# One shared stage order replaced by a separate order of pieces for each engine in the software-pipelined macaron kernel

A Trainium2 kernel in raw Bass, reviewed for correctness before it was run.

## The reference

~~~python
import numpy as np
import jax
import jax.numpy as jnp
def _softmax(x, axis=-1):
    return jax.nn.softmax(x, axis=axis)
def _gelu(x):
    return jax.nn.gelu(x, approximate=True)
def _silu(x):
    return jax.nn.silu(x)
def _sigmoid(x):
    return jax.nn.sigmoid(x)
def _layernorm(x, axis=-1, eps=1e-05):
    m = jnp.mean(x, axis=axis, keepdims=True)
    v = jnp.var(x, axis=axis, keepdims=True)
    return (x - m) / jnp.sqrt(v + eps)
def _scatter_add(tgt, idx, src, axis=0):
    return tgt.at[idx].add(src)
def _segment_sum(src, seg, n):
    return jax.ops.segment_sum(src, seg, n)
kernel_name = 'mk_macaron_d1_jaxref_r4_6484c9'
def setup_inputs(seed: int=0):
    np.random.seed(seed)
    _w = jnp.asarray
    def _L0_attn_setup():
        import jax, jax.numpy as jnp
        import numpy as np
        BATCH, L, DM, N, R = (2, 512, 256, 16, 64)
        DT_MIN, DT_MAX = (0.001, 0.1)
        key = jax.random.key(seed)
        ks = jax.random.split(key, 6)
        x = jax.random.normal(ks[0], (BATCH, L, DM), jnp.float32)
        W_in = jax.random.normal(ks[1], (DM, 2 * N), jnp.float32) / np.sqrt(DM)
        b_in = jnp.zeros((2 * N,), jnp.float32)
        W_dt1 = jax.random.normal(ks[2], (DM, R), jnp.float32) / np.sqrt(DM)
        b_dt1 = jnp.zeros((R,), jnp.float32)
        dt_std = R ** (-0.5)
        W_dt2 = jax.random.uniform(ks[3], (R, DM), jnp.float32, minval=-dt_std, maxval=dt_std)
        u = jax.random.uniform(ks[4], (DM,), jnp.float32)
        dt0 = jnp.exp(u * (np.log(DT_MAX) - np.log(DT_MIN)) + np.log(DT_MIN))
        b_dt2 = dt0 + jnp.log(-jnp.expm1(-dt0))
        A_row = -(1.0 + jnp.arange(N, dtype=jnp.float32))
        A = jnp.tile(A_row[None, None, None, :], (1, 1, DM, 1))
        D = jnp.ones((DM,), jnp.float32)
        return {'x': x, 'W_in': W_in, 'b_in': b_in, 'W_dt1': W_dt1, 'b_dt1': b_dt1, 'W_dt2': W_dt2, 'b_dt2': b_dt2, 'A': A, 'D': D}
    _L0_attn_in = _L0_attn_setup()
    def _L0_ffn_setup():
        import jax, jax.numpy as jnp
        import numpy as np
        BLOCK = 16
        _GRID = jnp.array([0.0, 0.5, 1.0, 1.5, 2.0, 3.0, 4.0, 6.0], dtype=jnp.float32)
        _MID = jnp.array([0.25, 0.75, 1.25, 1.75, 2.5, 3.5, 5.0], dtype=jnp.float32)
        def fp4_quant_dequant(x):
            shape = x.shape
            xb = x.reshape(shape[:-1] + (shape[-1] // BLOCK, BLOCK))
            scale = jnp.max(jnp.abs(xb), axis=-1, keepdims=True) / 6.0
            scale = jnp.maximum(scale, jnp.float32(1e-12))
            xn = xb / scale
            idx = jnp.searchsorted(_MID, jnp.abs(xn))
            q = _GRID[idx] * jnp.sign(xn) * scale
            return q.reshape(shape)
        def fp4_linear(x, w):
            xq = fp4_quant_dequant(x)
            wq = fp4_quant_dequant(w)
            return jnp.einsum('bsk,nk->bsn', xq, wq)
        key = jax.random.key(seed)
        k1, k2, k3, k4 = jax.random.split(key, 4)
        H, I = (256, 704)
        x = jax.random.normal(k1, (4, 1024, H), dtype=jnp.float32)
        w_gate = jax.random.normal(k2, (I, H), dtype=jnp.float32) * 0.02
        w_up = jax.random.normal(k3, (I, H), dtype=jnp.float32) * 0.02
        w_down = jax.random.normal(k4, (H, I), dtype=jnp.float32) * 0.02
        return {'x': x, 'w_gate': w_gate, 'w_up': w_up, 'w_down': w_down}
    _L0_ffn_in = _L0_ffn_setup()
    _d = {'L0_attn_x': _L0_attn_in['x'], 'L0_attn_W_in': _L0_attn_in['W_in'], 'L0_attn_b_in': _L0_attn_in['b_in'], 'L0_attn_W_dt1': _L0_attn_in['W_dt1'], 'L0_attn_b_dt1': _L0_attn_in['b_dt1'], 'L0_attn_W_dt2': _L0_attn_in['W_dt2'], 'L0_attn_b_dt2': _L0_attn_in['b_dt2'], 'L0_attn_A': _L0_attn_in['A'], 'L0_attn_D': _L0_attn_in['D'], 'L0_ffn_w_gate': _L0_ffn_in['w_gate'], 'L0_ffn_w_up': _L0_ffn_in['w_up'], 'L0_ffn_w_down': _L0_ffn_in['w_down']}
    _x0 = _d['L0_attn_x']
    _d['L0_attn_x'] = jax.random.normal(jax.random.fold_in(jax.random.key(seed), 1), (32, 512, 256), dtype=_x0.dtype)
    del _x0
    return _d
def reference(L0_attn_x, L0_attn_W_in, L0_attn_b_in, L0_attn_W_dt1, L0_attn_b_dt1, L0_attn_W_dt2, L0_attn_b_dt2, L0_attn_A, L0_attn_D, L0_ffn_w_gate, L0_ffn_w_up, L0_ffn_w_down):
    def _L0_attn_ref(x, W_in, b_in, W_dt1, b_dt1, W_dt2, b_dt2, A, D):
        import jax, jax.numpy as jnp
        import numpy as np
        BATCH, L, DM, N, R = (2, 512, 256, 16, 64)
        DT_MIN, DT_MAX = (0.001, 0.1)
        BC = x @ W_in + b_in
        Bm, Cm = (BC[..., :N], BC[..., N:])
        dt = jax.nn.softplus((x @ W_dt1 + b_dt1) @ W_dt2 + b_dt2)
        dt = jnp.clip(dt, 1e-07, 1000000.0)
        tmp = A * dt[..., None]
        A_bar = jnp.exp(tmp)
        B_barX = jnp.expm1(tmp) / tmp * dt[..., None] * Bm[:, :, None, :] * x[..., None]
        def combine(e1, e2):
            a1, b1 = e1
            a2, b2 = e2
            return (a1 * a2, a2 * b1 + b2)
        _, h = jax.lax.associative_scan(combine, (A_bar, B_barX), axis=1)
        return jnp.sum(h * Cm[:, :, None, :], axis=-1) + D * x
    def _L0_ffn_ref(x, w_gate, w_up, w_down):
        import jax, jax.numpy as jnp
        import numpy as np
        BLOCK = 16
        _GRID = jnp.array([0.0, 0.5, 1.0, 1.5, 2.0, 3.0, 4.0, 6.0], dtype=jnp.float32)
        _MID = jnp.array([0.25, 0.75, 1.25, 1.75, 2.5, 3.5, 5.0], dtype=jnp.float32)
        def fp4_quant_dequant(x):
            shape = x.shape
            xb = x.reshape(shape[:-1] + (shape[-1] // BLOCK, BLOCK))
            scale = jnp.max(jnp.abs(xb), axis=-1, keepdims=True) / 6.0
            scale = jnp.maximum(scale, jnp.float32(1e-12))
            xn = xb / scale
            idx = jnp.searchsorted(_MID, jnp.abs(xn))
            q = _GRID[idx] * jnp.sign(xn) * scale
            return q.reshape(shape)
        def fp4_linear(x, w):
            xq = fp4_quant_dequant(x)
            wq = fp4_quant_dequant(w)
            return jnp.einsum('bsk,nk->bsn', xq, wq)
        gate = fp4_linear(x, w_gate)
        y = fp4_linear(x, w_up)
        h = jax.nn.silu(gate) * y
        return fp4_linear(h, w_down)
    x = L0_attn_x
    x = x + 0.5 * _L0_ffn_ref(_layernorm(x, axis=-1), L0_ffn_w_gate, L0_ffn_w_up, L0_ffn_w_down)
    x = x + _L0_attn_ref(_layernorm(x, axis=-1), L0_attn_W_in, L0_attn_b_in, L0_attn_W_dt1, L0_attn_b_dt1, L0_attn_W_dt2, L0_attn_b_dt2, L0_attn_A, L0_attn_D)
    x = x + 0.5 * _L0_ffn_ref(_layernorm(x, axis=-1), L0_ffn_w_gate, L0_ffn_w_up, L0_ffn_w_down)
    return x
_drawn_inputs = setup_inputs
def setup_inputs(seed=0):
    import zlib
    import numpy as np
    out = dict(_drawn_inputs(seed))
    spreads = {'L0_attn_b_in': (0.0, 0.718), 'L0_attn_b_dt1': (0.0, 0.8), 'L0_attn_D': (1.0, 0.2)}
    factors = {'L0_ffn_w_gate': 2.718}
    for name, (base, spread) in spreads.items():
        noise = np.random.default_rng([zlib.crc32(name.encode()), seed]).standard_normal(out[name].shape)
        drawn = base * np.exp(spread * noise) if base else spread * noise
        out[name] = jnp.asarray(drawn.astype(out[name].dtype))
    for name, factor in factors.items():
        out[name] = (out[name] * factor).astype(out[name].dtype)
    return out
~~~

## The kernel before

This version passed the check below.

Parts that the change does not touch are left out, as marked.

~~~python
from contextlib import ExitStack
import concourse.bass as bass
from concourse import mybir
ALU = mybir.AluOpType
ACT = mybir.ActivationFunctionType
AX = mybir.AxisListType
F32 = mybir.dt.float32
F16 = mybir.dt.float16
BF16 = mybir.dt.bfloat16
I32 = mybir.dt.int32
P = 128
BLOCK = 16
LN_EPS = 1e-5
MIN_SCALE = 1e-12
EXP_MASK = 0x7F800000
ONE_EXP = 2.0 ** 23
MAGIC = 1.5 * 2.0 ** 22
TIE_DOWN = 1.0 - 2.0 ** -22
BC_PARTS = 3
X_UP = 2.0 ** 11
S_UP = 11
ORDER = """
    A.gu0 A.gu1 S.ln A.gu2 A.hid0 C.ln A.gu3 S.proj A.hid1 A.hid2 A.hid3 A.gu4 A.qh0 A.mh0 C.qx S.dt A.hid4
    S.bc A.gu5 S.r0 A.hid5 A.qp0 S.u0 S.u1 S.r1 S.g0 A.gu6 S.w0 S.w1 S.g1 S.w2 S.u2 C.mx S.w3 A.gu7 S.p0
    A.hid6 S.r2 S.w4 A.ht0 S.g2 S.u3 C.tx0 S.g3 A.hid7 C.qy S.w5 A.ht1 S.p1 S.u4 S.r3 A.qh1 S.u5 S.g4 S.g5
    S.u6 C.tx1 S.r4 A.dn0 S.w6 C.gu0 S.w7 A.mh1 S.p2 S.u7 S.g6 S.g7 S.w8 C.hid0 S.u8 C.gu1 S.w9 C.gu2 S.p3
    C.hid1 S.u9 S.g8 S.r5 S.r6 S.w10 S.g9 C.gu3 A.qp1 S.w11 A.res0 C.hid2 S.u10 S.p4 S.u11 S.w12 A.dn1 S.w13
    S.g10 S.r7 S.g11 S.p5 S.w14 S.u12 C.hid3 S.g12 A.ht2 C.gu4 S.u13 C.qh0 C.hid4 A.res1 A.ht3 S.u14 C.gu5
    S.g13 S.w15 S.r8 S.p6 C.mh0 C.hid5 S.u15 S.w16 S.g14 S.g15 A.dn2 S.u16 S.w17 S.r9 S.p7 S.g16 S.r10 S.u17
    S.w18 A.res2 S.w19 S.g17 S.p8 S.u18 C.qp0 S.w20 S.r11 S.u19 S.g18 S.g19 S.u20 C.gu6 S.w21 S.p9 S.w22 S.u21
    C.gu7 S.g20 S.g21 C.hid6 S.u22 S.w23 C.ht0 S.r12 S.p10 A.dn3 C.hid7 C.ht1 C.qh1 S.w24 S.w25 S.u23 S.g22
    C.dn0 A.res3 S.u24 C.mh1 S.r13 S.g23 S.p11 S.u25 S.w26 S.g24 S.r14 C.res0 S.w27 C.dn1 S.g25 N.ln S.w28
    C.ht2 S.r15 S.u26 S.p12 S.w29 S.u27 C.qp1 C.res1 S.g26 S.g27 S.u28 C.ht3 N.qx S.g28 C.dn2 S.w30 N.mx S.u29
    S.p13 S.w31 S.u30 C.res2 S.g29 C.dn3 S.p14 N.tx0 N.qy S.u31 S.g30 N.tx1 S.g31 S.p15 C.res3 S.y
"""
def order(stages):
    pieces = []
    for word in ORDER.split():
        stage, piece = word.split(".")
        name = piece.rstrip("0123456789")
        if stage in stages:
            pieces.append((stage, name, int(piece[len(name):] or 0)))
    return pieces
class Count:
    def __init__(self, sem, per_unit):
        self.sem, self.per_unit = sem, per_unit
    def at(self, unit, n):
        return unit * self.per_unit + n
def first(unit):
    return isinstance(unit, int) and unit == 0
def macaron_program(nc, x, W_in, b_in, W_dt1, b_dt1, W_dt2, b_dt2, A, D, w_gate, w_up, w_down, out):
    NSEQ, L, DM = x.shape
    F = w_gate.shape[0]
    N = A.shape[3]
    R = W_dt1.shape[1]
    K3 = BC_PARTS * N
    FH = F // 2
    T = L // P
    G = DM // P
    XB_ = DM // BLOCK
    HB = F // BLOCK
    FC = -(-F // P)
    WR = 2 * HB
    NR = F // WR
    assert DM == 2 * P and L == 512 and F % WR == 0 and FH <= 512 and T == 4
    ctx = ExitStack()
    with ctx:
        def sb(name, shape, dt=F32):
            return ctx.enter_context(nc.sbuf_tensor(name, shape, dt))
        def psum(name, shape, dt=F32):
            return ctx.enter_context(nc.psum_tensor(name, shape, dt))
        def count(name, per_unit=0):
            return Count(ctx.enter_context(nc.semaphore(name)), per_unit)
        gu_ps = psum("gu_ps", [P, 2, 512])
        tr_ps = psum("tr_ps", [P, 8, P], F16)
        dn_ps = psum("dn_ps", [P, 512])
        y_ps = psum("y_ps", [P, G, L])
        w_ps = psum("w_ps", [P, L])
        rep_ps = psum("rep_ps", [P, L])
        ident = sb("ident", [P, P])
        ident16 = sb("ident16", [P, P], F16)
        ones = sb("ones", [P, P])
        minus_half = sb("minus_half", [P, T])
        wgu = sb("wgu", [P, G, 2, 2 * F], F16)
        wd = sb("wd", [P, 2, FC, DM], F16)
        w_max = sb("w_max", [P, 3])
        w_top = sb("w_top", [P, 3])
        w_exp = sb("w_exp", [P, 3])
        w_up_by = sb("w_up_by", [P, 3])
        w_back = sb("w_back", [P, 3])
# ... lines 91 to 96 left out
        W_B = sb("W_B", [P, G, N])
# ... lines 98 to 135 left out
        grid = sb("grid", [P, 2 * F], F16)
        qx = sb("qx", [P, 2, T, DM], F16)
        qh = sb("qh", [P, 2, T, FC * P], F16)
        qxT = sb("qxT", [P, T // 2, 8, P], F16)
# ... lines 140 to 155 left out
        soft = sb("soft", [P, G, L])
        dt = sb("dt", [P, G, L])
        bx = sb("bx", [P, 2, T, DM])
        decay = sb("decay", [P, 2, G, L])
# ... lines 160 to 219 left out
        W_STEPS = 20
# ... lines 221 to 238 left out
        def _(sp):
# ... lines 240 to 272 left out
            load(2, 1)
            with sp.Fori(2, NSEQ - 1) as it:
                load(it + 1, it * 2 - 2)
                store(it - 2, it * 2 - 1)
            store(NSEQ - 3, 2 * NSEQ - 3)
            store(NSEQ - 2, 2 * NSEQ - 2)
            store(NSEQ - 1, 2 * NSEQ - 1)
            sp.wait_ge(stored.sem, stored.at(NSEQ - 1, 16))
        @block.gpsimd
        def _(pool):
            g = nc.gpsimd
            g.memset(ones[:], 1.0).then_inc(pool_const.sem, 1)
            g.memset(minus_half[:], -0.5).then_inc(pool_const.sem, 1)
            g.memset(qh[:], 0.0).then_inc(pool_const.sem, 1)
            g.memset(wd[:], 0.0).then_inc(pool_const.sem, 1)
            g.memset(w_max[:], 0.0).then_inc(pool_const.sem, 1)
            pool.wait_ge(pool_const.sem, 1)
            g.affine_select(out=ident[:], in_=ones[:], compare_op=ALU.is_equal, fill=0.0, base=0,
                            pattern=[[-1, P]], channel_multiplier=1).then_inc(pool_const.sem, 1)
            for m in range(3):
                pool.wait_ge(w_step.sem, W_STEPS * m + 4)
                g.partition_all_reduce(w_top[:, m:m + 1], w_max[:, m:m + 1], P,
                                       bass.bass_isa.ReduceOp.max).then_inc(w_all.sem, 1)
            def norm(unit, var, neg, rstd, nmr, ln, done, xhat):
                pool.wait_ge(ln.sem, ln.at(unit, 10))
                if not first(unit):
                    pool.wait_ge(xhat.sem, xhat.at(unit - 1, T))
                g.tensor_tensor(rstd[:], var[:], minus_half[:], ALU.pow).then_inc(done.sem, 1)
                pool.wait_ge(done.sem, done.at(unit, 1))
                g.tensor_tensor(nmr[:], neg[:], rstd[:], ALU.mult).then_inc(done.sem, 1)
            def start(seq):
                pool.wait_ge(s_xhat.sem, s_xhat.at(seq, T))
                if not first(seq):
                    pool.wait_ge(y_done.sem, y_done.at(seq - 1, G))
                g.tensor_tensor(x_s[:], s_xh[:], D_rep[:].unsqueeze(1).broadcast_to([P, T, DM]),
                                ALU.mult).then_inc(s_start.sem, 1)
                pool.wait_ge(s_start.sem, s_start.at(seq, 1))
                g.tensor_tensor(x_s[:], x_s[:], x_a[:], ALU.add).then_inc(s_start.sem, 1)
            def round_to_grid(q, step, at, done, k, parts, vals, magics, grids):
                for i, cols in enumerate(parts):
                    pool.wait_ge(step.sem, step.at(q, at + i))
                    g.tensor_tensor(vals[:, cols], vals[:, cols], magics[:, cols], ALU.add).then_inc(done.sem, 1)
                for i, cols in enumerate(parts):
                    pool.wait_ge(done.sem, done.at(q, 4 * k + 1 + i))
                    g.tensor_tensor(grids[:, cols], vals[:, cols], magics[:, cols],
                                    ALU.subtract).then_inc(done.sem, 1)
            def body(it, pieces, pass_a, pass_c, pass_n):
                unit = {"A": pass_a, "C": pass_c, "N": pass_n, "S": it - 1}
                for stage, step, k in pieces:
                    if step == "ln" and stage == "S":
                        norm(unit["S"], s_var, s_neg, s_rstd, s_nmr, s_ln, s_norm, s_xhat)
                    elif step == "ln":
                        norm(unit[stage], f_var, f_neg, f_rstd, f_nmr, f_ln, f_norm, f_xhat)
                    elif step == "proj":
                        start(unit["S"])
                    elif step == "mx":
                        halves = [slice(0, T // 2 * DM), slice(T // 2 * DM, T * DM)]
                        round_to_grid(unit[stage], qx_step, 12, grid_x, 0, halves, x_val, x_magic, x_grid)
                    elif step == "mh":
                        tiles = [slice(t * F, (t + 1) * F) for t in range(2)]
                        round_to_grid(unit[stage], qh_step, 18 * k + 12, grid_h, k, tiles, val, magic, grid)
            body(-1, order("N"), None, None, 0)
            body(0, order("AN"), 0, None, 1)
            body(1, order("ASN"), 1, None, 2)
            with pool.Fori(2, NSEQ - 1) as it:
                body(it, order("ASCN"), it * 2 - 2, it * 2 - 1, it * 2)
            body(NSEQ - 1, order("ASC"), 2 * NSEQ - 4, 2 * NSEQ - 3, None)
            body(NSEQ, order("SC"), None, 2 * NSEQ - 2, None)
            body(NSEQ + 1, order("C"), None, 2 * NSEQ - 1, None)
        @block.vector
        def _(dve):
            v = nc.vector
            def blocks(t, nb, inner):
                return t.rearrange("p (t i b) -> p t i b" if not inner else "p (t i b) -> p t b i", i=BLOCK, b=nb)
            def over_positions(t, nb, groups):
                r = t.rearrange("p (t b) -> p t b", b=nb).unsqueeze(2)
                return r.broadcast_to([t.shape[0], groups, BLOCK, nb])
            def to_exponent(step, rows, parts, nb, source, base, recips, vals, magics):
                def cols(t, part):
                    return t[0:rows, (part[0] - parts[0][0]) * nb * BLOCK:(part[1] - parts[0][0]) * nb * BLOCK]
                dve.wait_ge(step.sem, base)
                for k, part in enumerate(parts):
                    v.tensor_tensor(blocks(cols(vals, part), nb, False), source(part),
                                    over_positions(recips[0:rows, part[0] * nb:part[1] * nb], nb, part[1] - part[0]),
                                    ALU.mult).then_inc(step.sem, 1)
                for k, part in enumerate(parts):
                    dve.wait_ge(step.sem, base + 1 + k)
                    v.tensor_scalar(cols(magics, part).bitcast(I32), cols(vals, part).bitcast(I32), EXP_MASK, None,
                                    ALU.bitwise_and).then_inc(step.sem, 1)
            dve.wait_ge(pool_const.sem, 6)
            v.tensor_copy(ident16[:], ident[:]).then_inc(dve_const.sem, 1)
            v.tensor_tensor(is_row[:], ident[0:K3, 0:N], ident[0:K3, N:2 * N], ALU.add).then_inc(dve_const.sem, 1)
            dve.wait_ge(dve_const.sem, 2)
            v.tensor_tensor(is_row[:], is_row[:], ident[0:K3, 2 * N:3 * N], ALU.add).then_inc(dve_const.sem, 1)
            dve.wait_ge(dve_const.sem, 3)
            v.tensor_copy(pick_row[:], is_row[:].unsqueeze(2).broadcast_to([K3, N, P])).then_inc(dve_const.sem, 1)
            dve.wait_ge(consts_in.sem, (7 + 2 * BC_PARTS + G) * 16)
            v.reciprocal(inv_A[:], A_sb[:]).then_inc(dve_const.sem, 1)
            dve.wait_ge(dve_const.sem, 5)
            for gi in range(G):
                for n in range(N):
                    v.tensor_scalar(diag_A[:, gi, n, :], ident[:], inv_A[:, gi, n:n + 1], None,
                                    ALU.mult).then_inc(dve_const.sem, 1)
            w_val, w_magic = (t[:].rearrange("p a g l -> p (a g l)") for t in (state, decay))
            w_grid = c_state[:].rearrange("p a g l -> p (a g l)").bitcast(F16)
            for m, (rows, groups, nb) in enumerate(mats):
                base = W_STEPS * m
                src = matrix(m)
                parts = [(0, groups // 2), (groups // 2, groups)]
                ns = groups * nb
                natural = src.rearrange("p (t b i) -> p t i b", i=BLOCK, b=nb)
                dve.wait_ge(w_in[m].sem, 16 * [2 * NR, 2 * NR, 1][m])
                v.tensor_reduce(amax[0:rows, 0:ns], src.rearrange("p (t b i) -> p (t b) i", i=BLOCK, b=nb), AX.X,
                                ALU.max, apply_absolute_value=True).then_inc(w_step.sem, 1)
                dve.wait_ge(w_step.sem, base + 1)
                v.tensor_scalar(scale[0:rows, 0:ns], amax[0:rows, 0:ns], 1.0 / 6.0, MIN_SCALE, ALU.mult,
                                ALU.max).then_inc(w_step.sem, 1)
                dve.wait_ge(w_step.sem, base + 2)
                v.reciprocal(recip[0:rows, 0:ns], scale[0:rows, 0:ns]).then_inc(w_step.sem, 1)
                v.tensor_reduce(w_max[0:rows, m:m + 1], scale[0:rows, 0:ns], AX.X, ALU.max).then_inc(w_step.sem, 1)
                dve.wait_ge(w_step.sem, base + 3)
# ... lines 394 to 427 left out
                for u, (mu, c, cuts, dst, k) in enumerate(units):
                    if mu != m:
                        continue
                    for i, (a, w) in enumerate(cuts):
                        n = sum(len(units[j][2]) for j in range(u)) + i + 1
                        dve.wait_ge(w_hi.sem, w_hi.at(0, n))
                        v.scalar_tensor_tensor(dst[i][:, 1], gu_flat[0:k, a:a + w],
                                               w_up_by[0:k, m:m + 1], dst[i][:, 0], ALU.mult,
                                               ALU.subtract).then_inc(w_lo.sem, 1)
            def stats(unit, src, st, mv, var, neg, ln, norm):
                for t in range(T):
                    v.bn_stats(st[:, t, :], src[:, t, :]).then_inc(ln.sem, 1)
                if not first(unit):
                    dve.wait_ge(norm.sem, norm.at(unit - 1, 2))
                dve.wait_ge(ln.sem, ln.at(unit, T))
                dve.sem_inc(waited.sem, 1)
                for t in range(T):
                    v.bn_aggr(mv[:, t, :], st[:, t, :]).then_inc(ln.sem, 1)
                dve.wait_ge(ln.sem, ln.at(unit, 2 * T))
                v.tensor_scalar(var[:], mv[:, :, 1], LN_EPS, None, ALU.add).then_inc(ln.sem, 1)
                v.tensor_scalar(neg[:], mv[:, :, 0], -1.0, None, ALU.mult).then_inc(ln.sem, 1)
            x_halves = [(0, T // 2), (T // 2, T)]
            def finish_magic(step, base, parts, magics):
# ... lines 451 to 475 left out
            def parts_of_x(q):
# ... lines 477 to 479 left out
                for k, (a, b) in enumerate(x_halves):
                    dve.wait_ge(grid_x.sem, grid_x.at(q, 3 + k))
                    for part, s in ((0, x_scale_hi), (1, x_scale_lo)):
                        v.tensor_tensor(qx[:, part, a:b, :].rearrange("p t (i b) -> p t i b", b=nb),
                                        blocks(x_grid[:, a * nb * BLOCK:b * nb * BLOCK], nb, False),
                                        over_positions(s[:, a * nb:b * nb], nb, b - a),
# ... lines 486 to 564 left out
            def make_dt(seq):
                dve.wait_ge(soft_step.sem, soft_step.at(seq, 4 * G))
                v.tensor_tensor(dt[:], dt[:], soft[:], ALU.add).then_inc(dt_ready.sem, 1)
                dve.wait_ge(dt_ready.sem, dt_ready.at(seq, 1))
                v.tensor_scalar(dt[:], dt[:], 1e-7, 1e6, ALU.max, ALU.min).then_inc(dt_ready.sem, 1)
            def drive_of(seq, m):
                n, gi = m // G, m % G
# ... lines 572 to 592 left out
            def take_y(seq, pass_c):
                if pass_c is not None:
                    dve.wait_ge(ffn_done.sem, ffn_done.at(pass_c, T))
                dve.wait_ge(y_added.sem, y_added.at(seq, G * N))
                dve.wait_ge(s_start.sem, s_start.at(seq, 2))
                for b in range(G):
                    v.tensor_tensor(x_c[:, 2 * b:2 * b + 2, :], x_s[:, 2 * b:2 * b + 2, :],
                                    y_ps[:, b, :].rearrange("p (t d) -> p t d", d=DM), ALU.add).then_inc(y_done.sem, 1)
            def body(it, pieces, pass_a, pass_c, pass_n):
                q = {"A": pass_a, "C": pass_c, "N": pass_n}
                src = {"A": x_in, "C": x_c, "N": x_in}
                dst = {"A": x_a, "C": x_out}
                seq = it - 1
                for stage, step, k in pieces:
                    if step == "ln" and stage == "S":
                        a_before = 0 if isinstance(it, int) and it == 1 else it * 2 - 4
                        dve.wait_ge(ffn_done.sem, ffn_done.at(a_before, T))
                        stats(seq, x_a, s_stats, s_mv, s_var, s_neg, s_ln, s_norm)
                    elif step == "ln":
                        if stage == "N":
                            dve.wait_ge(x_loaded.sem, x_loaded.at(it + 1, 16))
                        else:
                            dve.wait_ge(y_done.sem, y_done.at(it - 2, G))
                        stats(q[stage], src[stage], f_stats, f_mv, f_var, f_neg, f_ln, f_norm)
                    elif step == "dt":
                        make_dt(seq)
                    elif step == "bc":
                        take_B(seq)
                        split_C(seq)
                    elif step == "u":
                        drive_of(seq, k)
                    elif step == "g":
                        state_of(seq, k)
                    elif step == "p":
                        times_c(seq, k)
                    elif step == "y":
                        take_y(seq, pass_c)
                    elif step == "qx":
                        exponents_of_x(q[stage])
                    elif step == "qy":
                        parts_of_x(q[stage])
                    elif step == "hid":
                        hidden(q[stage], k)
                    elif step == "qh":
                        exponents_of_h(q[stage], k, row_back[:, "AC".index(stage)])
                    elif step == "qp":
                        parts_of_h(q[stage], k)
                    elif step == "res":
                        if stage == "C" and k == 0:
                            if not first(it - 2):
                                dve.wait_ge(stored.sem, stored.at(it - 2 - 1, 16))
                        ffn_residual(q[stage], k, src[stage], dst[stage], row_back[:, "AC".index(stage)])
            body(-1, order("N"), None, None, 0)
            body(0, order("AN"), 0, None, 1)
            body(1, order("ASN"), 1, None, 2)
            dve.wait_ge(ffn_done.sem, ffn_done.at(1, T))
            with dve.Fori(2, NSEQ - 1) as it:
                body(it, order("ASCN"), it * 2 - 2, it * 2 - 1, it * 2)
            body(NSEQ - 1, order("ASC"), 2 * NSEQ - 4, 2 * NSEQ - 3, None)
            body(NSEQ, order("SC"), None, 2 * NSEQ - 2, None)
            body(NSEQ + 1, order("C"), None, 2 * NSEQ - 1, None)
        @block.scalar
        def _(act):
            a = nc.scalar
            for u, (m, c, cuts, dst, k) in enumerate(units):
                act.wait_ge(w_tr.sem, w_tr.at(0, u + 1))
                act.wait_ge(w_step.sem, W_STEPS * (m + 1))
                for i, (c0, w) in enumerate(cuts):
                    a.activation(dst[i][:, 0], gu_flat[0:k, c0:c0 + w], ACT.Copy,
                                 scale=w_up_by[0:k, m:m + 1]).then_inc(w_hi.sem, 1)
            def normalise(unit, src, rstd, nmr, xh, norm, xhat):
                act.wait_ge(norm.sem, norm.at(unit, 2))
                for t in range(T):
                    a.activation(xh[:, t, :], src[:, t, :], ACT.Identity, bias=nmr[:, t:t + 1],
                                 scale=rstd[:, t:t + 1]).then_inc(xhat.sem, 1)
            def take_x(q, pair):
                act.wait_ge(tx_full.sem, tx_full.at(q, pair + 1))
                if not first(q):
                    act.wait_ge(gu_ready.sem, gu_ready.at(q - 1, 8 * pair + 8))
                a.copy(qxT[:, pair], x_bank(pair)).then_inc(tx_out.sem, 1)
            def take_h(q, t):
                if t >= 2:
                    act.wait_ge(dn_ready.sem, dn_ready.at(q, t - 1))
                else:
                    if not first(q):
                        act.wait_ge(dn_ready.sem, dn_ready.at(q - 1, T + t - 1))
                for part in range(2):
                    act.wait_ge(tr_full.sem, tr_full.at(q, 2 * t + part + 1))
                    a.copy(qhT[:, t % 2, part * FC:(part + 1) * FC], tr_ps[:, 0:FC]).then_inc(tr_out.sem, 1)
            def silu(q, k):
                act.wait_ge(gu_ready.sem, gu_ready.at(q, 2 * k + 1))
                if k >= 2:
                    act.wait_ge(hid_ready.sem, hid_ready.at(q, k - 1))
                else:
                    if not first(q):
                        act.wait_ge(hid_ready.sem, hid_ready.at(q - 1, 2 * T - 1 + k))
                a.activation(gate[:, k % 2 * FH:(k % 2 + 1) * FH], gu_ps[:, 0, 0:FH], ACT.Silu,
                             scale=w_back[:, 0:1]).then_inc(silu_ready.sem, 1)
            def project(seq):
                if not first(seq):
                    act.wait_ge(B_ps.sem, B_ps.at(seq - 1, 1))
                for gi in range(G):
                    act.wait_ge(xT_ps.sem, xT_ps.at(seq, gi + 1))
                    a.copy(xT[:, gi, :], y_ps[:, gi, :]).then_inc(xT_ready.sem, 1)
                act.wait_ge(r_ps.sem, r_ps.at(seq, 1))
                a.activation(rT[:], y_ps[0:R, 0, :], ACT.Identity, bias=b_dt1_sb[:]).then_inc(r_ready.sem, 1)
                act.wait_ge(C_ps.sem, C_ps.at(seq, 1))
                a.activation(C_ch[:], rep_ps[0:K3, :], ACT.Identity, bias=b_C3[:]).then_inc(C_ready.sem, 1)
                if not first(seq):
                    act.wait_ge(dt_ready.sem, dt_ready.at(seq - 1, 2))
                for gi in range(G):
                    act.wait_ge(z_ps.sem, z_ps.at(seq, gi + 1))
                    a.activation(soft[:, gi, :], y_ps[:, gi, :], ACT.Abs,
                                 bias=b_dt2_sb[:, gi:gi + 1]).then_inc(soft_step.sem, 1)
                if not first(seq):
                    act.wait_ge(decay_ready.sem, decay_ready.at(seq - 1, G * N))
                for gi in range(G):
                    a.activation(dt[:, gi, :], y_ps[:, gi, :], ACT.Relu,
                                 bias=b_dt2_sb[:, gi:gi + 1]).then_inc(soft_step.sem, 1)
                act.wait_ge(soft_step.sem, soft_step.at(seq, G))
                for gi in range(G):
                    a.activation(soft[:, gi, :], soft[:, gi, :], ACT.Exp, scale=-1.0).then_inc(soft_step.sem, 1)
                act.wait_ge(soft_step.sem, soft_step.at(seq, 3 * G))
                for gi in range(G):
                    a.activation(soft[:, gi, :], soft[:, gi, :], ACT.Ln, bias=1.0).then_inc(soft_step.sem, 1)
            def bx_and_decay(seq, n):
                if n == 0:
                    act.wait_ge(B_ready.sem, B_ready.at(seq, 1))
                    act.wait_ge(dt_ready.sem, dt_ready.at(seq, 2))
                if n >= 2:
                    act.wait_ge(w_ready.sem, w_ready.at(seq, G * (n - 1)))
                else:
                    if not first(seq):
                        act.wait_ge(w_ready.sem, w_ready.at(seq - 1, G * (N - 1 + n)))
                for t in range(T):
                    last = a.activation(bx[:, n % 2, t, :], s_xh[:, t, :], ACT.Copy, scale=B_tok[:, t, n:n + 1])
                last.then_inc(bx_ready.sem, 1)
                for gi in range(G):
                    if n >= 2:
                        act.wait_ge(state_ready.sem, state_ready.at(seq, G * (n - 2) + gi + 1))
                    a.activation(decay[:, n % 2, gi, :], dt[:, gi, :], ACT.Exp,
                                 scale=A_sb[:, gi, n:n + 1]).then_inc(decay_ready.sem, 1)
            def body(it, pieces, pass_a, pass_c, pass_n):
                q = {"A": pass_a, "C": pass_c, "N": pass_n}
                src = {"A": x_in, "C": x_c, "N": x_in}
                for stage, step, k in pieces:
                    if step == "ln" and stage == "S":
                        if not first(it - 1):
                            act.wait_ge(xT_ps.sem, xT_ps.at(it - 1 - 1, G))
                            act.wait_ge(s_start.sem, s_start.at(it - 1 - 1, 1))
                            act.wait_ge(bx_ready.sem, bx_ready.at(it - 1 - 1, N))
                        normalise(it - 1, x_a, s_rstd, s_nmr, s_xh, s_norm, s_xhat)
                    elif step == "ln":
                        if not first(q[stage]):
                            act.wait_ge(qx_ready.sem, qx_ready.at(q[stage] - 1, 4))
                        normalise(q[stage], src[stage], f_rstd, f_nmr, f_xh, f_norm, f_xhat)
                    elif step == "proj":
                        project(it - 1)
                    elif step == "r":
                        bx_and_decay(it - 1, k)
                    elif step == "tx":
                        take_x(q[stage], k)
                    elif step == "gu":
                        silu(q[stage], k)
                    elif step == "ht":
                        take_h(q[stage], k)
            body(-1, order("N"), None, None, 0)
            body(0, order("AN"), 0, None, 1)
            body(1, order("ASN"), 1, None, 2)
            with act.Fori(2, NSEQ - 1) as it:
                body(it, order("ASCN"), it * 2 - 2, it * 2 - 1, it * 2)
            body(NSEQ - 1, order("ASC"), 2 * NSEQ - 4, 2 * NSEQ - 3, None)
            body(NSEQ, order("SC"), None, 2 * NSEQ - 2, None)
            body(NSEQ + 1, order("C"), None, 2 * NSEQ - 1, None)
        @block.tensor
        def _(pe):
            te = nc.tensor
            pe.wait_ge(pool_const.sem, 6)
            cuts_before = 0
            for u, (m, c, cuts, dst, k) in enumerate(units):
                rows, groups, nb = mats[m]
                pe.wait_ge(w_step.sem, W_STEPS * m + 17)
                if u:
                    pe.wait_ge(w_lo.sem, w_lo.at(0, cuts_before))
                cuts_before += len(cuts)
                width = nb * BLOCK
                for r in range(groups):
                    col = r * rows if r < bank_rows or m == 2 else 512 + (r - bank_rows) * rows
                    last = te.transpose(gu_flat[0:k, col:col + rows],
                                        matrix(m)[:, r * width + c * P:r * width + c * P + k],
                                        ident[0:rows, 0:rows])
                last.then_inc(w_tr.sem, 1)
            pe.wait_ge(dve_const.sem, 5 + G * N)
            pe.wait_ge(w_lo.sem, w_lo.at(0, cuts_before))
            def tr_free(q, n):
                if n:
                    pe.wait_ge(tr_out.sem, tr_out.at(q, n))
                else:
                    if not first(q):
                        pe.wait_ge(tr_out.sem, tr_out.at(q - 1, tr_out.per_unit))
            def transpose_x(q, pair):
                pe.wait_ge(qx_ready.sem, qx_ready.at(q, 2 * pair + 2))
                if not first(q):
                    pe.wait_ge(hid_ready.sem, hid_ready.at(q - 1, 2 * T))
                for t in range(2):
                    for part in range(2):
                        for c in range(G):
                            last = te.transpose(x_bank(pair)[:, 4 * t + 2 * part + c],
                                                qx[:, part, 2 * pair + t, c * P:(c + 1) * P], ident16[:])
                last.then_inc(tx_full.sem, 1)
            def transpose_h(q, t):
                pe.wait_ge(qh_ready.sem, qh_ready.at(q, 2 * t + 2))
                for part in range(2):
                    tr_free(q, 2 * t + part)
                    for c in range(FC):
                        last = te.transpose(tr_ps[:, c], qh[:, part, t, c * P:(c + 1) * P], ident16[:])
                    last.then_inc(tr_full.sem, 1)
            PARTS = ((0, 0), (0, 1), (1, 0))
            def gate_up(q, k):
                t = k // 2
                for m in range(2):
                    if k == 0:
                        pe.wait_ge(tx_out.sem, tx_out.at(q, 2))
                    elif m == 0:
                        pe.wait_ge(silu_ready.sem, silu_ready.at(q, k))
                    else:
# ... lines 819 to 862 left out
                                         W_B[:, gi, :], start=gi == 0, stop=gi == G - 1)
                last.then_inc(B_ps.sem, 1)
                pe.wait_ge(r_ready.sem, r_ready.at(seq, 1))
                for gi in range(G):
                    te.matmul(y_ps[:, gi, :], W_dt2_sb[:, gi * P:(gi + 1) * P], rT[:], start=True,
                              stop=True).then_inc(z_ps.sem, 1)
            def to_channels(seq, m):
                n, gi = m // G, m % G
                pe.wait_ge(bx_ready.sem, bx_ready.at(seq, n + 1))
                if m:
                    pe.wait_ge(drive_ready.sem, drive_ready.at(seq, m))
                for t in range(T):
                    last = te.transpose(w_ps[:, t * P:(t + 1) * P], bx[:, n % 2, t, gi * P:(gi + 1) * P], ident[:])
                last.then_inc(w_ready.sem, 1)
            def repeat_c(seq, n):
                if n:
                    pe.wait_ge(c_state_ready.sem, c_state_ready.at(seq, G * n))
                else:
                    pe.wait_ge(C_step.sem, C_step.at(seq, 5))
                te.matmul(rep_ps[:], pick_row[:, n, :], C_parts[:], start=True, stop=True).then_inc(rep_full.sem, 1)
            def add_y(seq, n):
                if n == 0:
                    pe.wait_ge(soft_step.sem, soft_step.at(seq, 2 * G))
                for gi in range(G):
                    pe.wait_ge(c_state_ready.sem, c_state_ready.at(seq, G * n + gi + 1))
                    for t in range(T):
                        col = t % 2 * DM + gi * P
                        last = te.matmul(y_ps[:, t // 2, col:col + P], c_state[:, n % 2, gi, t * P:(t + 1) * P],
                                         diag_A[:, gi, n, :], start=(n, gi, t % 2) == (0, 0, 0),
                                         stop=(n, gi, t % 2) == (N - 1, G - 1, 1))
                    last.then_inc(y_added.sem, 1)
            def body(it, pieces, pass_a, pass_c, pass_n):
                q = {"A": pass_a, "C": pass_c, "N": pass_n}
                for stage, step, k in pieces:
                    if step == "proj":
                        project(it - 1)
                    elif step == "w":
                        if k == 0:
                            repeat_c(it - 1, 0)
                        to_channels(it - 1, k)
                    elif step == "p":
                        add_y(it - 1, k)
                        if k + 1 < N:
                            repeat_c(it - 1, k + 1)
                    elif step == "tx":
                        transpose_x(q[stage], k)
                    elif step == "gu":
                        gate_up(q[stage], k)
                    elif step == "ht":
                        transpose_h(q[stage], k)
                    elif step == "dn":
                        down(q[stage], k)
            body(-1, order("N"), None, None, 0)
            body(0, order("AN"), 0, None, 1)
            body(1, order("ASN"), 1, None, 2)
            with pe.Fori(2, NSEQ - 1) as it:
                body(it, order("ASCN"), it * 2 - 2, it * 2 - 1, it * 2)
            body(NSEQ - 1, order("ASC"), 2 * NSEQ - 4, 2 * NSEQ - 3, None)
            body(NSEQ, order("SC"), None, 2 * NSEQ - 2, None)
            body(NSEQ + 1, order("C"), None, 2 * NSEQ - 1, None)
_INS = ["L0_attn_x", "L0_attn_W_in", "L0_attn_b_in", "L0_attn_W_dt1", "L0_attn_b_dt1", "L0_attn_W_dt2",
        "L0_attn_b_dt2", "L0_attn_A", "L0_attn_D", "L0_ffn_w_gate", "L0_ffn_w_up", "L0_ffn_w_down"]
def kernel(**inputs):
    import numpy as _np
    import concourse.bacc as _bacc
    from concourse import mybir as _mybir
    from concourse.bass_utils import run_bass_kernel_spmd as _run
    nc = _bacc.Bacc("TRN2", target_bir_lowering=False, num_devices=1)
    arrays, args = {}, []
    for name in _INS:
        a = _np.ascontiguousarray(inputs[name])
        arrays[f"in_{name}"] = a
        args.append(nc.dram_tensor(f"in_{name}", a.shape, _mybir.dt.from_np(a.dtype), kind="ExternalInput").ap())
    shape = arrays["in_L0_attn_x"].shape
    args.append(nc.dram_tensor("out_0", shape, _mybir.dt.float32, kind="ExternalOutput").ap())
    macaron_program(nc, *args)
    r = _run(nc, [arrays], core_ids=[0])
    return r.results[0]["out_0"]
~~~

## The change

The pipeline overlaps the first FFN (A), the state-space stage (S), the second FFN (C) and the next sequence's preparation (N). Until now all four compute engines walked a single `ORDER` list and skipped the pieces that were not theirs. The change gives PE, DVE, ACT and POOL a list each, so that every engine can issue its pieces in the sequence that suits its own load. The piece bodies and all semaphore waits stay as they were; only `order(engine, stages)` and the lists are new.

~~~diff
--- before.py
+++ after.py
@@ -18,25 +18,37 @@
 TIE_DOWN = 1.0 - 2.0 ** -22
 BC_PARTS = 3
 X_UP = 2.0 ** 11
 S_UP = 11
-ORDER = """
-    A.gu0 A.gu1 S.ln A.gu2 A.hid0 C.ln A.gu3 S.proj A.hid1 A.hid2 A.hid3 A.gu4 A.qh0 A.mh0 C.qx S.dt A.hid4
-    S.bc A.gu5 S.r0 A.hid5 A.qp0 S.u0 S.u1 S.r1 S.g0 A.gu6 S.w0 S.w1 S.g1 S.w2 S.u2 C.mx S.w3 A.gu7 S.p0
-    A.hid6 S.r2 S.w4 A.ht0 S.g2 S.u3 C.tx0 S.g3 A.hid7 C.qy S.w5 A.ht1 S.p1 S.u4 S.r3 A.qh1 S.u5 S.g4 S.g5
-    S.u6 C.tx1 S.r4 A.dn0 S.w6 C.gu0 S.w7 A.mh1 S.p2 S.u7 S.g6 S.g7 S.w8 C.hid0 S.u8 C.gu1 S.w9 C.gu2 S.p3
-    C.hid1 S.u9 S.g8 S.r5 S.r6 S.w10 S.g9 C.gu3 A.qp1 S.w11 A.res0 C.hid2 S.u10 S.p4 S.u11 S.w12 A.dn1 S.w13
-    S.g10 S.r7 S.g11 S.p5 S.w14 S.u12 C.hid3 S.g12 A.ht2 C.gu4 S.u13 C.qh0 C.hid4 A.res1 A.ht3 S.u14 C.gu5
-    S.g13 S.w15 S.r8 S.p6 C.mh0 C.hid5 S.u15 S.w16 S.g14 S.g15 A.dn2 S.u16 S.w17 S.r9 S.p7 S.g16 S.r10 S.u17
-    S.w18 A.res2 S.w19 S.g17 S.p8 S.u18 C.qp0 S.w20 S.r11 S.u19 S.g18 S.g19 S.u20 C.gu6 S.w21 S.p9 S.w22 S.u21
-    C.gu7 S.g20 S.g21 C.hid6 S.u22 S.w23 C.ht0 S.r12 S.p10 A.dn3 C.hid7 C.ht1 C.qh1 S.w24 S.w25 S.u23 S.g22
-    C.dn0 A.res3 S.u24 C.mh1 S.r13 S.g23 S.p11 S.u25 S.w26 S.g24 S.r14 C.res0 S.w27 C.dn1 S.g25 N.ln S.w28
-    C.ht2 S.r15 S.u26 S.p12 S.w29 S.u27 C.qp1 C.res1 S.g26 S.g27 S.u28 C.ht3 N.qx S.g28 C.dn2 S.w30 N.mx S.u29
-    S.p13 S.w31 S.u30 C.res2 S.g29 C.dn3 S.p14 N.tx0 N.qy S.u31 S.g30 N.tx1 S.g31 S.p15 C.res3 S.y
-"""
-def order(stages):
+ORDER = {
+    "PE": """
+    A.gu0 A.gu1 A.gu2 A.gu3 S.proj0 A.gu4 A.gu5 S.w0 S.w1 S.w2 S.w3 A.gu6 S.w4 S.p0 A.gu7 S.w5 C.tx0 C.tx1 S.p1
+    S.w6 A.ht0 C.gu0 A.dn0 A.ht1 S.w7 S.p2 S.w8 C.gu1 S.w9 S.w10 S.p3 A.dn1 S.w11 S.w12 C.gu2 S.p4 S.w13 C.gu3
+    A.ht2 S.p5 C.gu4 C.gu5 S.w14 A.ht3 S.w15 A.dn2 S.w16 S.p6 S.w17 S.w18 S.p7 S.w19 A.dn3 S.w20 S.p8 S.w21
+    S.w22 C.gu6 S.w23 C.gu7 S.p9 C.ht0 C.ht1 C.dn0 S.w24 S.w25 S.w26 S.p10 C.dn1 S.w27 S.p11 S.w28 C.ht2 C.ht3
+    S.p12 S.w29 C.dn2 S.w30 S.p13 S.w31 S.p14 C.dn3 N.tx0 N.tx1 S.p15
+    """,
+    "DVE": """
+    S.ln0 C.ln0 A.hid0 A.hid1 C.qx0 A.hid2 A.hid3 A.qh0 C.qy0 S.dt0 A.hid4 S.bc0 A.qp0 S.u0 A.hid5 S.u1 S.g0
+    S.g1 S.u2 S.p0 S.u3 S.g2 S.g3 A.hid6 S.u4 S.p1 S.u5 S.g4 S.g5 A.hid7 A.qh1 S.u6 S.p2 S.u7 S.g6 A.res0 C.hid0
+    S.u8 S.g7 S.g8 S.u9 S.p3 S.u10 S.g9 A.qp1 S.p4 S.u11 C.hid1 S.g10 S.g11 S.u12 C.hid2 S.p5 S.u13 C.hid3 C.qh0
+    C.hid4 S.g12 S.g13 S.u14 A.res1 S.p6 S.u15 S.g14 S.g15 S.u16 A.res2 S.p7 S.u17 S.g16 S.g17 S.u18 S.p8 S.u19
+    S.g18 S.g19 S.u20 C.hid5 A.res3 S.u21 S.g20 S.g21 C.qp0 S.u22 S.p9 C.hid6 S.g22 C.hid7 S.u23 C.qh1 N.ln0
+    S.u24 S.g23 C.res0 S.u25 S.p10 S.g24 S.g25 S.u26 S.p11 S.u27 C.qp1 S.g26 N.qx0 S.p12 S.u28 S.g27 S.g28
+    C.res1 S.u29 S.p13 C.res2 S.u30 S.g29 S.p14 S.u31 N.qy0 S.g30 S.g31 S.p15 C.res3 S.y0
+    """,
+    "ACT": """
+    A.gu0 A.gu1 S.ln0 C.ln0 A.gu2 A.gu3 S.proj0 A.gu4 A.gu5 S.r0 S.r1 S.r2 A.gu6 A.gu7 S.r3 A.ht0 C.tx0 C.tx1
+    S.r4 A.ht1 C.gu0 C.gu1 S.r5 S.r6 C.gu2 C.gu3 S.r7 A.ht2 C.gu4 A.ht3 S.r8 S.r9 C.gu5 S.r10 S.r11 C.gu6 C.gu7
+    C.ht0 C.ht1 S.r12 S.r13 S.r14 N.ln0 C.ht2 C.ht3 S.r15 N.tx0 N.tx1
+    """,
+    "POOL": """
+    S.ln0 C.ln0 C.mx0 A.mh0 A.mh1 C.mh0 N.ln0 C.mh1 N.mx0 S.proj0
+    """,
+}
+def order(engine, stages):
     pieces = []
-    for word in ORDER.split():
+    for word in ORDER[engine].split():
         stage, piece = word.split(".")
         name = piece.rstrip("0123456789")
         if stage in stages:
             pieces.append((stage, name, int(piece[len(name):] or 0)))
@@ -330,16 +342,16 @@
                         round_to_grid(unit[stage], qx_step, 12, grid_x, 0, halves, x_val, x_magic, x_grid)
                     elif step == "mh":
                         tiles = [slice(t * F, (t + 1) * F) for t in range(2)]
                         round_to_grid(unit[stage], qh_step, 18 * k + 12, grid_h, k, tiles, val, magic, grid)
-            body(-1, order("N"), None, None, 0)
-            body(0, order("AN"), 0, None, 1)
-            body(1, order("ASN"), 1, None, 2)
+            body(-1, order("POOL", "N"), None, None, 0)
+            body(0, order("POOL", "AN"), 0, None, 1)
+            body(1, order("POOL", "ASN"), 1, None, 2)
             with pool.Fori(2, NSEQ - 1) as it:
-                body(it, order("ASCN"), it * 2 - 2, it * 2 - 1, it * 2)
-            body(NSEQ - 1, order("ASC"), 2 * NSEQ - 4, 2 * NSEQ - 3, None)
-            body(NSEQ, order("SC"), None, 2 * NSEQ - 2, None)
-            body(NSEQ + 1, order("C"), None, 2 * NSEQ - 1, None)
+                body(it, order("POOL", "ASCN"), it * 2 - 2, it * 2 - 1, it * 2)
+            body(NSEQ - 1, order("POOL", "ASC"), 2 * NSEQ - 4, 2 * NSEQ - 3, None)
+            body(NSEQ, order("POOL", "SC"), None, 2 * NSEQ - 2, None)
+            body(NSEQ + 1, order("POOL", "C"), None, 2 * NSEQ - 1, None)
         @block.vector
         def _(dve):
             v = nc.vector
             def blocks(t, nb, inner):
@@ -641,17 +653,17 @@
                         if stage == "C" and k == 0:
                             if not first(it - 2):
                                 dve.wait_ge(stored.sem, stored.at(it - 2 - 1, 16))
                         ffn_residual(q[stage], k, src[stage], dst[stage], row_back[:, "AC".index(stage)])
-            body(-1, order("N"), None, None, 0)
-            body(0, order("AN"), 0, None, 1)
-            body(1, order("ASN"), 1, None, 2)
+            body(-1, order("DVE", "N"), None, None, 0)
+            body(0, order("DVE", "AN"), 0, None, 1)
+            body(1, order("DVE", "ASN"), 1, None, 2)
             dve.wait_ge(ffn_done.sem, ffn_done.at(1, T))
             with dve.Fori(2, NSEQ - 1) as it:
-                body(it, order("ASCN"), it * 2 - 2, it * 2 - 1, it * 2)
-            body(NSEQ - 1, order("ASC"), 2 * NSEQ - 4, 2 * NSEQ - 3, None)
-            body(NSEQ, order("SC"), None, 2 * NSEQ - 2, None)
-            body(NSEQ + 1, order("C"), None, 2 * NSEQ - 1, None)
+                body(it, order("DVE", "ASCN"), it * 2 - 2, it * 2 - 1, it * 2)
+            body(NSEQ - 1, order("DVE", "ASC"), 2 * NSEQ - 4, 2 * NSEQ - 3, None)
+            body(NSEQ, order("DVE", "SC"), None, 2 * NSEQ - 2, None)
+            body(NSEQ + 1, order("DVE", "C"), None, 2 * NSEQ - 1, None)
         @block.scalar
         def _(act):
             a = nc.scalar
             for u, (m, c, cuts, dst, k) in enumerate(units):
@@ -755,16 +767,16 @@
                     elif step == "gu":
                         silu(q[stage], k)
                     elif step == "ht":
                         take_h(q[stage], k)
-            body(-1, order("N"), None, None, 0)
-            body(0, order("AN"), 0, None, 1)
-            body(1, order("ASN"), 1, None, 2)
+            body(-1, order("ACT", "N"), None, None, 0)
+            body(0, order("ACT", "AN"), 0, None, 1)
+            body(1, order("ACT", "ASN"), 1, None, 2)
             with act.Fori(2, NSEQ - 1) as it:
-                body(it, order("ASCN"), it * 2 - 2, it * 2 - 1, it * 2)
-            body(NSEQ - 1, order("ASC"), 2 * NSEQ - 4, 2 * NSEQ - 3, None)
-            body(NSEQ, order("SC"), None, 2 * NSEQ - 2, None)
-            body(NSEQ + 1, order("C"), None, 2 * NSEQ - 1, None)
+                body(it, order("ACT", "ASCN"), it * 2 - 2, it * 2 - 1, it * 2)
+            body(NSEQ - 1, order("ACT", "ASC"), 2 * NSEQ - 4, 2 * NSEQ - 3, None)
+            body(NSEQ, order("ACT", "SC"), None, 2 * NSEQ - 2, None)
+            body(NSEQ + 1, order("ACT", "C"), None, 2 * NSEQ - 1, None)
         @block.tensor
         def _(pe):
             te = nc.tensor
             pe.wait_ge(pool_const.sem, 6)
@@ -911,16 +923,16 @@
                     elif step == "ht":
                         transpose_h(q[stage], k)
                     elif step == "dn":
                         down(q[stage], k)
-            body(-1, order("N"), None, None, 0)
-            body(0, order("AN"), 0, None, 1)
-            body(1, order("ASN"), 1, None, 2)
+            body(-1, order("PE", "N"), None, None, 0)
+            body(0, order("PE", "AN"), 0, None, 1)
+            body(1, order("PE", "ASN"), 1, None, 2)
             with pe.Fori(2, NSEQ - 1) as it:
-                body(it, order("ASCN"), it * 2 - 2, it * 2 - 1, it * 2)
-            body(NSEQ - 1, order("ASC"), 2 * NSEQ - 4, 2 * NSEQ - 3, None)
-            body(NSEQ, order("SC"), None, 2 * NSEQ - 2, None)
-            body(NSEQ + 1, order("C"), None, 2 * NSEQ - 1, None)
+                body(it, order("PE", "ASCN"), it * 2 - 2, it * 2 - 1, it * 2)
+            body(NSEQ - 1, order("PE", "ASC"), 2 * NSEQ - 4, 2 * NSEQ - 3, None)
+            body(NSEQ, order("PE", "SC"), None, 2 * NSEQ - 2, None)
+            body(NSEQ + 1, order("PE", "C"), None, 2 * NSEQ - 1, None)
 _INS = ["L0_attn_x", "L0_attn_W_in", "L0_attn_b_in", "L0_attn_W_dt1", "L0_attn_b_dt1", "L0_attn_W_dt2",
         "L0_attn_b_dt2", "L0_attn_A", "L0_attn_D", "L0_ffn_w_gate", "L0_ffn_w_up", "L0_ffn_w_down"]
 def kernel(**inputs):
     import numpy as _np
~~~

## The check

The check is the build for the chip, then a run in the instruction-level simulator with its race detector on. The run must end, and the outputs must be finite and agree with the reference within bounds. The ways it can end:

A. it passes
B. a data race: two accesses to the same memory (SBUF, PSUM or DRAM) that nothing orders, a PSUM bank conflict among them
C. a semaphore race: a wait that different increments can meet, or an increment or clear that is not ordered with a wait and can change what the wait sees
D. deadlock or hang: instructions wait on each other for ever, whether the build finds the cycle, the simulator stops, or the run times out
E. NaN or inf turns up in an output or on the way
F. wrong values: finite, but they differ from the reference by more than the check allows
G. a read of memory that was never written or still holds another tile's data, or an access out of bounds
H. the build refuses the kernel: no space, an operand or instruction that the hardware rules do not allow, or a check of the builder such as low-precision accumulation
I. the chip stops the program with an error

## The review, before the run

The piece bodies are unchanged. What can break is an ordering that the shared list gave for free, a semaphore count that assumes a sequence, or a cycle of waits.

**Counts.** The FFN semaphores count passes in the order A, C, N, so each FFN family must keep that order on its engine.
- DVE runs A.hid0–7 before C.hid0, A.qp1 before C.qh0, C.qp0 before C.qh1, and A.res3 before C.res0.
- PE and ACT keep A.gu7 < C.gu0, A.ht3 < C.ht0 and C.tx < N.tx. PE keeps A.dn3 < C.dn0.
- POOL keeps A.mh0, A.mh1, C.mh0, C.mh1.
- u0–31, g0–31, p0–15, w0–31 and r0–15 each appear once, in order. At most two drives are outstanding, as before. Each p(n) precedes g(2n+4).

**Deadlock.** A full trip traced through the visible waits completes.
- ACT's A.ht0 precedes C.tx0 while PE has C.tx0 and C.tx1 first. Those transposes wait only on `qx_ready` and `hid_ready`, so there is no cycle.
- ACT r14 needs w25, g24 and g25, all reachable before N.ln0. PE's C.ht2 then finds ACT ready.
- POOL N.ln0 before C.mh1 is fine, because DVE has C.qh1 then N.ln0 ahead of C.qp1.
- Within the trip, `S.proj0` last on POOL blocks only DVE's S.y0, which is also last.

**Buffers with safe order.**
- `s_xh`: ACT's S.ln waits `s_start.at(it - 1 - 1, 1)`.
- `x_s`: `start` waits `y_done`, and `take_y` waits `s_start.at(seq, 2)`.
- `grid`, `val` and `magic`: each qp precedes the next qh.
- `x_in`: N.ln follows A.res3 and the load.
- `gu_ps`, `tr_ps`, `w_ps`, `bx` and `decay` keep their waits or an equivalent chain. PSUM bank use is unchanged.

**Least trusted: `x_a`.** It is one [P, T, DM] buffer. In trip `it`, A.res0–3 write sequence `it` into it (`dst = {"A": x_a, ...}`). Stage S still needs sequence `it-1` from it in three places: DVE `stats`, ACT `normalise`, and POOL `start` (`g.tensor_tensor(x_s[:], x_s[:], x_a[:], ALU.add)`).

The visible A.res branch has no wait for `start`; only stage C waits there, on `stored`. `ffn_residual` is given a pass number and buffers, with no S count among its arguments.

The old list protected the read through program order. POOL ran S.proj before A.mh0, DVE's A.qp0 waited on A.mh0's `grid_h`, and A.res0 came after A.qp0.

The new POOL list is `S.ln0 C.ln0 C.mx0 A.mh0 A.mh1 C.mh0 N.ln0 C.mh1 N.mx0 S.proj0`. N.mx0 waits for DVE's N.qx0, which follows A.res3. So `start` always runs after all four tiles have been replaced.

At it=2, `start(1)` forms `s_xh(1)*D + x_a(2)`. With NSEQ=32, every sequence from 0 to 30 gets the next sequence's residual. Only trip NSEQ, which has no A stage, is right. The error is of the size of x itself, and finite.

**Race or wrong values?** The misplaced read appears ordered on both sides.
- A.res3 → `ffn_done` → load → `x_loaded` → N.ln0 → POOL comes before the read.
- In trip NSEQ-1, which has no N, the chain is A.res3, then C.qh1 on DVE, then C.mh1 on POOL. The Trainium skill's page "PSUM — Partial Sum Buffer" says that VectorE queues are strict FIFO. The kernel already relies on a later increment to cover earlier work (`last.then_inc(bx_ready.sem, 1)`).
- After the read, `take_y` waits `s_start.at(seq, 2)` before the next trip's A.res0.

The race detector should therefore stay silent, and the comparison with the reference should fail. A hidden wait on `start` inside A.res would turn this into a deadlock instead, since `start` sits behind work that follows A.res.

Dtypes, shapes, initialisation and operand rules are untouched.

A 4%, B 11%, C 2%, D 5%, E 1%, F 75%, G 1%, H 1%, I 0%.

Forecast: F.

## The result

The version gave wrong values.

~~~text
output 0 (32, 512, 256): relative error 6.797e-01 (under 2e-2 is asked for); farthest at (1, 121, 227): -2.249790668487549 for -9.220373153686523
~~~

## Why

**The fault.** The `"POOL"` list puts `S.proj0` last: `S.ln0 C.ln0 C.mx0 A.mh0 A.mh1 C.mh0 N.ln0 C.mh1 N.mx0 S.proj0`. On POOL that piece is `start`, whose second instruction reads the residual: `g.tensor_tensor(x_s[:], x_s[:], x_a[:], ALU.add)`.

There is one `x_a`. In trip `it`, stage S works on sequence `it - 1` and needs that sequence there. Stage A of the same trip writes sequence `it` into it, through `dst = {"A": x_a, "C": x_out}` and the A.res pieces on DVE.

**Order of events.** On DVE, A.res0 to A.res3 come before N.qx0. On POOL, N.mx0 comes before `S.proj0` and waits for `qx_step`, which N.qx0 advances. So when `start` runs, `x_a` already holds sequence `it`.

In trip 1, `order("POOL", "ASN")` gives S.ln0, A.mh0, A.mh1, N.ln0, N.mx0, S.proj0, so `start(0)` adds sequence 1. In trip 2, `start(1)` adds sequence 2. Trip `NSEQ - 1` has no N; there C.mh1 waits for C.qh1, which also follows A.res3. By this account sequences 0 to 30 are wrong. Sequence 31 is right, since trip `NSEQ` has no A stage.

`take_y` forms `x_c` from `x_s`, and stage C continues from it, so the wrong residual reaches the output.

**Numbers.** Everything is finite. The worst element is in sequence 1, one of those affected, and is off by about 6.97. The inputs are unit normal and the FFN terms look small. A swapped residual then gives a difference with standard deviation near 1.41, and 6.97 is about 4.9 of these, a natural extreme among 4,194,304 elements. The output is roughly x plus `D` times normalised x, with a standard deviation of about 2. If the relative error is a ratio of norms, about 0.7 is expected; 0.6797 was reported.

The other readers of `x_a` stay safe. DVE's S.ln0 is first in its list. ACT's S.ln0 precedes A.ht0, which A.dn0 and A.res0 need.

**Smallest repair (not run).** Move `S.proj0` in the `"POOL"` list to its old place before A.mh0:

`S.ln0 C.ln0 S.proj0 C.mx0 A.mh0 A.mh1 C.mh0 N.ln0 C.mh1 N.mx0`

A.qp0 consumes the grid that A.mh0 makes, and A.res0 follows A.qp0. `start` would therefore have read `x_a` before it is overwritten. By the code as printed, this restores the order of the data. The PE, DVE and ACT lists need no change for it.

Adding only a wait on `s_start` before A.res would hang. On DVE, A.res0 precedes N.qx0; on POOL, N.mx0 precedes `S.proj0`. A.res0 would wait for `S.proj0`, behind N.mx0, which waits for N.qx0, behind A.res0.

**Not settled.** One element is printed, so the set of wrong sequences comes from the code. The bodies of `ffn_residual`, `parts_of_h`, `exponents_of_x` and `down` are left out. No repaired run excludes a second, smaller fault in the new lists.

## On a chip

Yes. The late read is ordered after the overwrite by semaphore waits and program order, so a chip would add the next sequence's residual on every run and raise no error. This rests on the code; no chip run is shown.

## The review in hindsight

The forecast was right, in letter and cause. The deciding step was to name the three stage S readers of the single buffer `x_a` and to ask what had kept POOL's `start` ahead of A.res. The review found no wait on `start` there, and that the order came from the place of `S.proj` before `A.mh0` in the shared list, with A.qp0 waiting on `grid_h` and A.res0 after A.qp0. Reading the new POOL list to its end then showed `S.proj0` behind `N.mx0`.

It also separated wrong values from a race. It gave a chain of waits and program order from A.res3 to the read, and another from the read to the next trip's A.res0. The run reported wrong values, not a race, which agrees. Its worked case, `s_xh(1)*D + x_a(2)`, concerns sequence 1, where the farthest element lies.

It said openly that the argument depended on there being no wait inside `ffn_residual`, whose body is left out. The hang it attached to such a wait did not occur. No flaw of consequence appears.

## What to carry to other kernels

When one shared issue order is split into a list per engine, list every buffer whose old contents are read in the same trip that overwrites them. For each reader, name the wait that holds the writer back. If it was a position in the shared list, with the waits of other pieces that follow from it, the new lists must keep that whole chain or an equivalent chain, or gain a wait that closes no cycle, unless the old contents get a buffer of their own. A silent race detector says at most that it found no unordered accesses in that run, not that the read comes before the overwrite.
